# A change to a kernel

A Trainium2 kernel in raw Bass. Each change is traced through the code before it is run; then its result is given, and at the end why.

## The inputs

From the reference program:

~~~python
kernel_name = 'mk_conv_seq_d2_conv_nchw384_r4_2826e3'
~~~

The reference program's inputs, by name, type and shape:

~~~text
x: float32 [16, 96, 56, 56]
L0_conv_dw_w: float32 [96, 1, 7, 7]
L0_conv_dw_b: float32 [96]
L0_conv_ln_w: float32 [96]
L0_conv_ln_b: float32 [96]
L0_conv_w1: float32 [96, 384]
L0_conv_b1: float32 [384]
L0_conv_grn_gamma: float32 [384]
L0_conv_grn_beta: float32 [384]
L0_conv_w2: float32 [384, 96]
L0_conv_b2: float32 [96]
L1_conv_weight: float32 [96, 1, 3, 3]
L1_conv_bias: float32 [96]
~~~

## The kernel

This version passes the check below.

~~~python
from contextlib import ExitStack
import numpy as np
import concourse.bass as bass
from concourse import mybir
ALU = mybir.AluOpType
ACT = mybir.ActivationFunctionType
AX = mybir.AxisListType
F32 = mybir.dt.float32
F32R = mybir.dt.float32r
BF16 = mybir.dt.bfloat16
I32 = mybir.dt.int32
U32 = mybir.dt.uint32
NIMG, C, H, W = 16, 96, 56, 56
HID = 4 * C
HW = H * W
PAIR = 2 * W
NPAIR = H // 2
JP = NPAIR + 1
CB = 4
RUN = 4 * W
NRUN = H // 4
CR = CB * NRUN
CM = 2 * CR
NI2 = NIMG // 2
IG = 4
G = NIMG // IG
NBATCH = C // CB
NBODY = NBATCH // 2
HALO = 2
SLOTS = NPAIR + 2 * HALO
NPIX = NIMG * NPAIR
NCOL = NIMG * JP
LSTEP = 64
TW = 2 * LSTEP
LPAD = LSTEP
CH = 448
NCH = HW // CH
MT = HID // 128
FIX = 65536.0
AHEAD = ((0, 1), (2,), (3,), ())
LN_EPS = 1e-6
GRN_EPS = 1e-6
SQ_SPLIT = 4
SQ_WIDE = SQ_SPLIT * CH
Z_USES = ((NCH + 1) // 2, NCH // 2)
LEAD = 2
BLEAD = 1
def need(eng, sem, value):
    if isinstance(value, int) and value <= 0:
        return
    eng.wait_ge(sem, value)
def forwards(v, n):
    (part, (bank, _), (step, _)) = v.ap
    return bass.AP(tensor=v.tensor, offset=v.offset + LSTEP - 1,
                   ap=[part, [LSTEP, n], [bank, 2], [-1, W]])
def z_slot(p, t):
    return 2 * p + t % 2
def build(nc, x, dw_w, dw_b, ln_w, ln_b, w1, b1, grn_gamma, grn_beta, w2, b2, cw, cb, out):
    y_dram = nc.dram_tensor("y_scratch", (NIMG, C, H, W), F32)
    z_dram = nc.dram_tensor("z_scratch", (NIMG, C, H, W), F32)
    st_dram = nc.dram_tensor("stats_scratch", (2, NIMG, HW), F32)
    KA, KC = 4, 2
    lines_a = nc.dram_tensor("lines_a", (LPAD + C * TW * KA + TW + LPAD,), F32)
    lines_c = nc.dram_tensor("lines_c", (LPAD + C * TW * KC + TW + LPAD,), F32)
    with ExitStack() as ctx:
        def sb(name, shape, dt=F32):
            return ctx.enter_context(nc.sbuf_tensor(name, shape, dt))
        def sem(name):
            return ctx.enter_context(nc.semaphore(name))
        ident = sb("ident", [128, 128])
        ones = sb("ones", [128, 128])
        pick = sb("pick", [2, C], F32R)
        halves = sb("halves", [128, MT])
        bias_a = sb("bias_a", [TW, C])
        bias_c = sb("bias_c", [TW, C])
        rk = sb("rk", [TW, C])
        ck = sb("ck", [TW, C])
        w1h = sb("w1h", [C, HID], F32R)
        w1l = sb("w1l", [C, HID], F32R)
        b1t = sb("b1t", [128, MT])
        b1g = sb("b1g", [128, MT])
        w2r = sb("w2r", [128, MT, C])
        w2s = sb("w2s", [128, 2, MT, C])
        gam = sb("gam", [128, MT])
        bet = sb("bet", [128, MT])
        lnw = sb("lnw", [C, 1])
        lnb = sb("lnb", [C, 1])
        b2c = sb("b2c", [C, 1])
        cvec = sb("cvec", [C, 1])
        ss = sb("ss", [128, 2, MT, 2])
        ss3 = sb("ss3", [128, MT])
        gx = sb("gx", [128, MT])
        gsum = sb("gsum", [128, 1])
        gden = sb("gden", [128, 1])
        grec = sb("grec", [128, 1])
        gnx = sb("gnx", [128, MT])
        gsc = sb("gsc", [128, MT])
        ARENA, ARENA_R = 28672, 18816
        arena = sb("arena", [128, ARENA])
        arena_r = sb("arena_r", [128, ARENA_R], F32R)
        class Carve:
            def __init__(self, region, limit):
                self.region, self.limit, self.at = region, limit, 0
            def __call__(self, parts, *dims):
                size = int(np.prod(dims))
                v = self.region[0:parts, self.at:self.at + size]
                self.at += size
                assert self.at <= self.limit, self.at
                if len(dims) > 1:
                    names = "abcdef"[:len(dims)]
                    v = v.rearrange(f"p ({' '.join(names)}) -> p {' '.join(names)}",
                                    **{n: d for n, d in zip(names[1:], dims[1:])})
                return v
        conv, conv_r = Carve(arena, ARENA), Carve(arena_r, ARENA_R)
        xin = conv(CM, 2, NI2, RUN)
        toep = conv(PAIR, 2, CB, KA * TW)
        toep_h = conv_r(PAIR, 2, CB, KA * TW)
        toep_l = conv_r(PAIR, 2, CB, KA * TW)
        xt_h = conv_r(PAIR, 2, CB, SLOTS, NIMG)
        xt_l = conv_r(PAIR, 2, CB, SLOTS, NIMG)
        yt = conv(TW, 2, NI2, 2, 2, CB * NRUN)
        ost = conv(CM, 2, NI2, RUN)
        mean = conv(TW, NPIX)
        m2 = conv(TW, NPIX)
        dev = conv(TW, NPIX)
        dsq = conv(TW, 2, NPIX)
        rstd = conv(TW, NPIX)
        var = conv(TW, NPIX)
        root = conv(TW, NPIX)
        rstd_in = conv(TW, NPIX)
        res1 = conv(IG * NPAIR, G * PAIR)
        wa = conv(C, 49)
        wc = conv(C, 9)
        wc1 = conv(C, 9)
        wc2 = conv(C, 9)
        wc3 = conv(C, 9)
        la = conv(C, KA * TW)
        lc = conv(C, KC * TW)
        w1r = conv(C, HID)
        w1g = conv(C, HID)
        zrow = conv(1, TW + LPAD)
        bq = [conv(TW, C) for _ in range(3)]
        stb = conv_r(IG * NPAIR, 2, G * PAIR)
        mlp, mlp_r = Carve(arena, ARENA), Carve(arena_r, ARENA_R)
        yraw = mlp_r(C, 2, HW).bitcast(F32)
        rows = mlp_r(2, 2, HW)
        yh = mlp_r(C, HW)
        yl = mlp_r(C, HW)
        ct = mlp(C, 2, CH)
        xr = mlp(C, HW)
        hid = mlp(128, 2, MT, HW)
        vt = mlp(C, 2, CH)
        rt = mlp(C, 2, CH).bitcast(I32)
        dt = mlp(C, 2, CH)
        zt = mlp(C, 4, CH)
        sqd = mlp(128, SQ_WIDE // 2).bitcast(BF16)
        BANK = 512
        psum = ctx.enter_context(nc.psum_tensor("psum", [128, 8, BANK], F32))
        bank = [psum[:, i, :] for i in range(8)]
        p_in, p_conv = bank[0:2], bank[2:4]
        p_back = [psum[:, 4:6, :], psum[:, 6:8, :]]
        p_stat = psum[:, 0:2, :]
        p_h, p_rstd, p_o = bank[0:3], bank[3:5], bank[6:8]
        p_grn = [b[:, CH:CH + MT] for b in p_o]
        small_in = sem("small_in")
        dw_in = sem("dw_in")
        consts = sem("consts")
        prep = sem("prep")
        dve_chain = sem("dve_chain")
        halo = sem("halo")
        lines_made = sem("lines_made")
        lines_out = sem("lines_out")
        w1_made = sem("w1_made")
        b1_mm = sem("b1_mm")
        b1_made = sem("b1_made")
        stages = {k: {n: sem(f"{k}_{n}") for n in ("x0", "x1", "t0", "t1", "st0", "st1", "th", "tl", "tin", "xh", "xt",
                                                   "conv", "yt", "back", "out")} for k in "ac"}
        wel = sem("wel")
        m2_done = sem("m2_done")
        var_ready = sem("var_ready")
        root_ready = sem("root_ready")
        stat_in = sem("stat_in")
        stat_t = sem("stat_t")
        stat_split = sem("stat_split")
        stat_out = sem("stat_out")
        y_in = [sem("y_in0"), sem("y_in1")]
        x_in = [sem(f"x_in{t}") for t in range(NCH)]
        r_in = [sem("r_in0"), sem("r_in1")]
        bc_done = sem("bc_done")
        scale_done = sem("scale_done")
        yh_ready = sem("yh_ready")
        yn_ready = sem("yn_ready")
        xc_ready = sem("xc_ready")
        h_done = sem("h_done")
        gelu_done = sem("gelu_done")
        sq_act = sem("sq_act")
        ss_ready = sem("ss_ready")
        gx_ready = sem("gx_ready")
        gsum_done = sem("gsum_done")
        grn_step = sem("grn_step")
        w2_ready = sem("w2_ready")
        o_done = sem("o_done")
        v_ready = sem("v_ready")
        r_ready = sem("r_ready")
        d_ready = sem("d_ready")
        z_ready = sem("z_ready")
        z_out = [sem(f"z_out{i}") for i in range(4)]
        def tile_group(v, p, s, h):
            return v[:, p, :, HALO + h:HALO + NPAIR:2, IG * s:IG * s + IG].rearrange("p c m i -> p i c m")
        def bank_group(s, h):
            return p_in[s % 2][0:PAIR, IG * CR * h:IG * CR * (h + 1)].rearrange("p (i c m) -> p i c m", i=IG, c=CB)
        def rows_group(p, s):
            i = IG // 2 * s
            return ost[:, p, i:i + IG // 2, :].rearrange("p i (n r w) -> p (i n) r w", r=2, w=W)
        def bodies(eng, body, peeled=1):
            for it in range(peeled):
                body(it, it == 0, False)
            with eng.Fori(peeled, NBODY - 1) as it:
                body(it, False, False)
            body(NBODY - 1, False, True)
        def steps(eng, step):
            step(0, 0)
            step(1, 1)
            step(2, 0)
            with eng.Fori(1, (NIMG - 2) // 2) as q:
                step(2 * q + 1, 1)
                step(2 * q + 2, 0)
            step(NIMG - 1, 1)
            step(NIMG, 0)
        x_v = x.rearrange("b c h w -> b c (h w)")
        y_v = y_dram.ap().rearrange("b c h w -> b c (h w)")
        z_v = z_dram.ap().rearrange("b c h w -> b c (h w)")
        out_v = out.rearrange("b c h w -> b c (h w)")
        NSMALL = 11
        block = ctx.enter_context(nc.Block())
        @block.sync
        def _(sp):
            def load_rows(S, src, b, s):
                rows_of = src.rearrange("(i g) c (m t) -> g (c m) i t", g=2, t=RUN)
                for g in range(2):
                    sp.dma_start(xin[CR * g:CR * g + CR, s, :, :], rows_of[g][bass.ds(b * CR, CR)]).then_inc(S[f"x{s}"], 16)
            sp.dma_start(wa, dw_w.rearrange("c o h w -> c (o h w)")).then_inc(dw_in, 16)
            load_rows(stages["a"], x_v, 0, 0)
            for dst, src in ((wc, cw.rearrange("c o h w -> c (o h w)")),
                             (bias_a[:, :], dw_b.rearrange("(o c) -> o c", o=1).to_broadcast([TW, C])),
                             (bq[0], cb.rearrange("(o c) -> o c", o=1).to_broadcast([TW, C])),
                             (w1r, w1),
                             (b1t[:, :], b1.rearrange("(t p) -> p t", p=128)),
                             (w2r[:, :, :], w2.rearrange("(t p) c -> p t c", p=128)),
                             (gam[:, :], grn_gamma.rearrange("(t p) -> p t", p=128)),
                             (bet[:, :], grn_beta.rearrange("(t p) -> p t", p=128)),
                             (lnw[:, :], ln_w.rearrange("(p o) -> p o", o=1)),
                             (lnb[:, :], ln_b.rearrange("(p o) -> p o", o=1)),
                             (b2c[:, :], b2.rearrange("(p o) -> p o", o=1))):
                sp.dma_start(dst, src, allow_slow_non_contiguous=True).then_inc(small_in, 16)
            def store_lines(lines, made, kt):
                end = LPAD + C * TW * kt
                sp.dma_start(lines.ap()[LPAD:end].rearrange("(c n) -> c n", c=C), made).then_inc(lines_out, 16)
                sp.dma_start(lines.ap()[0:LPAD].rearrange("(o n) -> o n", o=1), zrow[:, 0:LPAD]).then_inc(lines_out, 16)
                sp.dma_start(lines.ap()[end:end + TW + LPAD].rearrange("(o n) -> o n", o=1), zrow).then_inc(lines_out, 16)
            sp.wait_ge(lines_made, 1)
            store_lines(lines_a, la, KA)
            sp.wait_ge(lines_out, 3 * 16)
            def load_tables(S, lines, kt, buf, b, s):
                for r in range(2):
                    shifted = bass.AP(tensor=lines, offset=b * (CB * kt * TW) + LPAD + r * LSTEP - (LSTEP - 1),
                                      ap=[[1, W], [kt * TW, CB], [1, kt * TW]])
                    sp.dma_start(buf[W * r:W * r + W, s, :, 0:kt * TW], shifted).then_inc(S[f"t{s}"], 16)
            def tables_a(b, s):
                need(sp, stages["a"]["tl"], CB * (b - 1))
                load_tables(stages["a"], lines_a, KA, toep, b, s)
            def tables_c(b, s):
                need(sp, stages["c"]["conv"], CB * (b - 1))
                load_tables(stages["c"], lines_c, KC, toep_h.bitcast(F32), b, s)
            def conv_transfers(S, src, dst, tables, ahead):
                runs_of = dst.rearrange("(i g) c (m t) -> g (c m) i t", g=2, t=RUN)
                def store(b, s):
                    sp.wait_ge(S["out"], G * b + G)
                    for g in range(2):
                        sp.dma_start(runs_of[g][bass.ds(b * CR, CR)], ost[CR * g:CR * g + CR, s, :, :]).then_inc(S[f"st{s}"], 16)
                def body(it, first, last):
                    for s in range(2):
                        b = 2 * it + s
                        if not (last and s == 1):
                            need(sp, S["tin"], G * b)
                            load_rows(S, src, b + 1, 1 - s)
                            if ahead:
                                tables(b + 1, 1 - s)
                        if not ahead:
                            tables(b, s)
                        if not (isinstance(b, int) and b < 3):
                            store(b - 3, 1 - s)
                bodies(sp, body, 2)
                for b in range(NBATCH - 3, NBATCH):
                    store(b, b % 2)
            tables_a(0, 0)
            conv_transfers(stages["a"], x_v, y_v, tables_a, True)
            sp.wait_ge(lines_made, 2)
            store_lines(lines_c, lc, KC)
            for s in range(2):
                sp.wait_ge(stages["a"][f"st{s}"], 32 * NBODY)
            sp.wait_ge(lines_out, 6 * 16)
            def load_y(i, p):
                need(sp, scale_done, NCH * (i - 1))
                sp.dma_start(yraw[:, p, :], y_v[i]).then_inc(y_in[p], 16)
            def load_stats(i, p):
                need(sp, bc_done, NCH * (i - 1))
                sp.dma_start(rows[:, p, :].bitcast(F32), st_dram.ap().rearrange("q i t -> i q t")[i]).then_inc(r_in[p], 16)
            def load_x(i, t):
                need(sp, v_ready, NCH * (i - 1) + t + 1)
                sp.dma_start(xr[:, CH * t:CH * t + CH], x_v[i][:, CH * t:CH * t + CH]).then_inc(x_in[t], 16)
            def store_z(i, p, t):
                sp.wait_ge(z_ready, NCH * i + t + 1)
                sp.dma_start(z_v[i][:, CH * t:CH * t + CH], zt[:, z_slot(p, t), :]).then_inc(z_out[z_slot(p, t)], 16)
            def step(i, p, more_y=True, more_x=True):
                if more_y:
                    load_y(i + 2, p)
                    load_stats(i + 2, p)
                for t in range(NCH):
                    store_z(i - 1, 1 - p, t)
                    if more_x:
                        load_x(i, t)
            load_y(0, 0)
            load_y(1, 1)
            sp.wait_ge(wel, 3 * C)
            for t in range(NCH):
                load_x(0, t)
            sp.wait_ge(stat_split, 1)
            sp.dma_start(st_dram.ap().rearrange("q (g i) (m t) -> (i m) (q g) t", i=IG, t=PAIR),
                         stb.rearrange("p q (g t) -> p (q g) t", g=G).bitcast(F32)).then_inc(stat_out, 16)
            sp.wait_ge(stat_out, 16)
            load_stats(0, 0)
            load_stats(1, 1)
            load_y(2, 0)
            load_stats(2, 0)
            step(1, 1)
            step(2, 0)
            with sp.Fori(1, (NIMG - 4) // 2) as q:
                step(2 * q + 1, 1)
                step(2 * q + 2, 0)
            step(NIMG - 3, 1)
            step(NIMG - 2, 0, more_y=False)
            step(NIMG - 1, 1, more_y=False)
            step(NIMG, 0, more_y=False, more_x=False)
            for k in range(4):
                sp.wait_ge(z_out[k], 16 * Z_USES[k % 2] * NIMG // 2)
            load_rows(stages["c"], z_v, 0, 0)
            sp.wait_ge(halo, 2)
            conv_transfers(stages["c"], z_v, out_v, tables_c, False)
            for s in range(2):
                sp.wait_ge(stages["c"][f"st{s}"], 32 * NBODY)
        @block.gpsimd
        def _(pool):
            pool.memset(ident[:, :], 0.0).then_inc(prep, 1)
            pool.iota(rk[:, :].bitcast(I32), pattern=[[1, C]], base=1, channel_multiplier=0).then_inc(prep, 1)
            pool.memset(ones[:, :], 1.0).then_inc(consts, 1)
            pool.memset(pick[:, :].bitcast(F32), 1.0).then_inc(consts, 1)
            pool.memset(halves[:, :], 0.5).then_inc(consts, 1)
            pool.wait_ge(prep, 2)
            pool.affine_select(out=ident[:, :], in_=ident[:, :], compare_op=ALU.not_equal, fill=1.0,
                               base=0, pattern=[[-1, 128]], channel_multiplier=1).then_inc(consts, 1)
            A = stages["a"]
            pool.wait_ge(halo, 1)
            def table_low(b, s, p):
                pool.wait_ge(A["th"], CB * b + s + 1)
                need(pool, A["conv"], CB * (b - 2) + s + 1)
                pool.tensor_tensor(toep_l[:, p, s, :], toep[:, p, s, :], toep_h[:, p, s, :].bitcast(F32), ALU.subtract).then_inc(A["tl"], 1)
            for s in range(CB):
                table_low(0, s, 0)
            def add(it, first, last):
                for k in range(2 * CB):
                    p, s = divmod(k, CB)
                    b = 2 * it + p
                    n = CB * b + s
                    if not (last and p == 1):
                        for q in AHEAD[s]:
                            table_low(b + 1, q, 1 - p)
                    pool.wait_ge(wel, 3 * n + 3)
                    need(pool, m2_done, n)
                    pool.tensor_tensor(m2, m2, dsq[:, k % 2, :], ALU.add).then_inc(m2_done, 1)
            bodies(pool, add)
            pool.wait_ge(stages["a"]["conv"], C)
            def low(i, p, t):
                n = NCH * i + t
                pool.wait_ge(yh_ready, n + 1)
                need(pool, h_done, MT * (n + 1 - NCH))
                pool.tensor_tensor(yl[:, CH * t:CH * t + CH], ct[:, (t + p) % 2, :], yh[:, CH * t:CH * t + CH].bitcast(F32),
                                   ALU.subtract).then_inc(yn_ready, 1)
            def step(i, p):
                fixed = isinstance(i, int)
                for t in range(NCH):
                    if t == NCH - 1 and not (fixed and i == NIMG):
                        pool.wait_ge(ss_ready, i + 1)
                        pool.tensor_tensor(gx[:, :], ss3[:, :], halves[:, :], ALU.pow).then_inc(gx_ready, 1)
                    if not (fixed and i >= NIMG - 1):
                        low(i + 1, 1 - p, t)
            for t in range(NCH):
                low(0, 0, t)
            steps(pool, step)
        @block.tensor
        def _(pe):
            pe.wait_ge(consts, 4)
            def bias_products():
                pe.wait_ge(small_in, 16 * NSMALL)
                pe.wait_ge(w1_made, 1)
                for t in range(MT):
                    nc.tensor.matmul(bank[6][:, t:t + 1], w1r[:, 128 * t:128 * t + 128], lnb[:, :], start=True, stop=True)
                nc.tensor.matmul(bank[6][0:C, LSTEP:LSTEP + HID], ones[0:C, 0:C], w1g, start=True, stop=True)
                for t in range(MT):
                    mm = nc.tensor.matmul(bank[7][0:C, 0:1], w2r[:, t, :], bet[:, t:t + 1], start=(t == 0), stop=(t == MT - 1))
                mm.then_inc(b1_mm, 1)
            def conv_stage(S, kt, slot0, parts, between=None):
                def tin(b, s, p):
                    n = G * b + s
                    if s == 0:
                        pe.wait_ge(S[f"x{p}"], 16 * (b - p) + 32)
                    need(pe, S["xt"], n - 1)
                    for h in range(2):
                        for i in range(IG // 2):
                            at = CM * (IG // 2 * h + i)
                            mm = nc.tensor.transpose(p_in[s % 2][0:PAIR, at:at + CM],
                                                     xin[:, p, IG // 2 * s + i, PAIR * h:PAIR * h + PAIR], ident[0:CM, 0:CM])
                    mm.then_inc(S["tin"], 1)
                def convolve(b, s, p, then_back):
                    n = CB * b + s
                    if s == 0:
                        if S is stages["a"]:
                            pe.wait_ge(S["tl"], CB * b + CB)
                        else:
                            pe.wait_ge(S[f"t{p}"], 16 * (b - p) + 32)
                        pe.wait_ge(S["xt"], G * b + G)
                    need(pe, S["yt"], n - 1)
                    todo = [(k, w, v) for k in range(kt) for w, v in parts]
                    for n, (k, w, v) in enumerate(todo):
                        if then_back and n == len(todo) - 1:
                            back_waits(b - 1, s)
                        mm = nc.tensor.matmul(p_conv[s % 2][:, 0:NCOL], w[:, p, s, TW * k:TW * k + TW],
                                              v[:, p, s, slot0 + k:slot0 + k + JP, :].rearrange("p j i -> p (j i)"),
                                              start=(n == 0), stop=(n == len(todo) - 1))
                    mm.then_inc(S["conv"], 1)
                def back_waits(b, s):
                    if s == 0:
                        pe.wait_ge(S["yt"], CB * b + CB)
                    need(pe, S["out"], G * b + s - 1)
                    if between and isinstance(b, int) and (b, s) == (0, 1):
                        pe.wait_ge(b1_made, 2)
                def back(b, s, p):
                    for n in range(IG):
                        i, h = divmod(n, 2)
                        i += IG // 2 * s
                        for r in range(2):
                            q = LSTEP * (1 - r)
                            mm = nc.tensor.transpose(p_back[s % 2][0:CM, 1 - r, LSTEP * n:LSTEP * n + LSTEP],
                                                     yt[q:q + LSTEP, p, i, (h + 1 - r) % 2].rearrange("p g m -> p (g m)"),
                                                     ident[q:q + LSTEP, q:q + LSTEP])
                    mm.then_inc(S["back"], 1)
                for s in range(G):
                    tin(0, s, 0)
                def body(it, first, last):
                    for p in range(2):
                        b = 2 * it + p
                        if between and first and p == 1:
                            between()
                        for s in range(G):
                            if not (last and p == 1):
                                for q in AHEAD[s]:
                                    tin(b + 1, q, 1 - p)
                            convolve(b, s, p, not (first and p == 0))
                            if not (first and p == 0):
                                back(b - 1, s, 1 - p)
                bodies(pe, body)
                for s in range(G):
                    back_waits(NBATCH - 1, s)
                    back(NBATCH - 1, s, 1)
            conv_stage(stages["a"], KA, 0, ((toep_h, xt_h), (toep_h, xt_l), (toep_l, xt_h)), bias_products)
            pe.wait_ge(stages["a"]["out"], C)
            pe.wait_ge(stat_in, 1)
            for g in range(G):
                for r in range(2):
                    a = LSTEP * (1 - r)
                    mm = nc.tensor.transpose(p_stat[0:IG * NPAIR, 1 - r, LSTEP * g:LSTEP * g + LSTEP],
                                             rstd_in[a:a + LSTEP, IG * NPAIR * g:IG * NPAIR * (g + 1)], ident[a:a + LSTEP, a:a + LSTEP])
            mm.then_inc(stat_t, 1)
            pe.wait_ge(stat_split, 1)
            def bcast(i, p, t):
                if t == 0:
                    pe.wait_ge(r_in[p], 8 * (i - p) + 16)
                need(pe, scale_done, NCH * i + t - 1)
                nc.tensor.matmul(p_rstd[(t + p) % 2][0:C, 0:CH], pick[:, :], rows[:, p, CH * t:CH * t + CH], start=True, stop=True).then_inc(bc_done, 1)
            def up(i, p, t):
                pe.wait_ge(yn_ready, NCH * i + t + 1)
                for m in range(MT):
                    need(pe, gelu_done, MT * (NCH * i + t) + m + 1 - MT)
                    w, cols = slice(128 * m, 128 * m + 128), slice(CH * t, CH * t + CH)
                    nc.tensor.matmul(p_h[m][:, 0:CH], w1h[:, w], yh[:, cols], start=True, stop=False)
                    nc.tensor.matmul(p_h[m][:, 0:CH], w1h[:, w], yl[:, cols], start=False, stop=False)
                    nc.tensor.matmul(p_h[m][:, 0:CH], w1l[:, w], yh[:, cols], start=False, stop=True).then_inc(h_done, 1)
            def down(i, p, t):
                if t == 0:
                    pe.wait_ge(w2_ready, i + 1)
                need(pe, v_ready, NCH * i + t - 1)
                k = (t + p) % 2
                for m in range(MT):
                    mm = nc.tensor.matmul(p_o[k][0:C, 0:CH], w2s[:, p, m, :], hid[:, p, m, CH * t:CH * t + CH],
                                          start=(m == 0), stop=(m == MT - 1))
                mm.then_inc(o_done, 1)
            def step(i, p):
                fixed = isinstance(i, int)
                head, tail = fixed and i == 0, fixed and i == NIMG
                ahead = not (fixed and i >= NIMG - 1)
                for t in range(NCH + LEAD):
                    if head and t < NCH - 1:
                        bcast(0, 0, t + 1)
                    if t < NCH and not tail:
                        up(i, p, t)
                    if t == 0 and not head:
                        pe.wait_ge(gx_ready, i)
                        need(pe, v_ready, NCH * (i - 1) - 1)
                        nc.tensor.matmul(p_grn[1 - p], ones[:, :], gx[:, :], start=True, stop=True).then_inc(gsum_done, 1)
                    if t >= LEAD and not head:
                        down(i - 1, 1 - p, t - LEAD)
                    if 0 <= t - BLEAD < NCH and ahead and not head:
                        bcast(i + 1, 1 - p, t - BLEAD)
                if head:
                    for t in range(NCH):
                        bcast(1, 1, t)
            bcast(0, 0, 0)
            steps(pe, step)
            pe.wait_ge(v_ready, NCH * NIMG)
            conv_stage(stages["c"], KC, 1, ((toep_h, xt_h), (toep_h, xt_l)))
        @block.scalar
        def _(act):
            act.wait_ge(small_in, 16 * NSMALL)
            act.wait_ge(halo, 1)
            def conv_stage(S, bias, scale, rows_too):
                def xt_copy(b, s, p):
                    act.wait_ge(S["tin"], G * b + s + 1)
                    if s == 0:
                        need(act, S["conv"], CB * (b - 1))
                    for h in range(2):
                        ins = nc.scalar.activation(tile_group(xt_h, p, s, h), bank_group(s, h), ACT.Identity)
                    ins.then_inc(S["xh"], 1)
                def yt_copy(b, s, p):
                    n = CB * b + s
                    act.wait_ge(S["conv"], n + 1)
                    if s == 0:
                        need(act, S["back"], G * (b - 1))
                    if S is stages["a"]:
                        need(act, wel, 3 * (n - 2 * CB) + 1)
                    cols = p_conv[s % 2][:, 0:NCOL].rearrange("p (j i g) -> p i g j", i=NI2, g=2)
                    to = yt[:, p].rearrange("p i q g (c m) -> p q i g c m", c=CB)[:, :, :, :, s, :]
                    for part, q, shift in ((slice(0, TW), 1, 0), (slice(0, LSTEP), 0, 0), (slice(LSTEP, TW), 0, 1)):
                        j = q + 2 * shift
                        ins = nc.scalar.activation(to[part, q], cols[part, :, :, j:j + 2 * NRUN - 1:2], ACT.Identity,
                                                   bias=bias[part, bass.ds(n, 1)], scale=scale)
                    ins.then_inc(S["yt"], 1)
                def out_copy(b, s, p):
                    act.wait_ge(S["back"], G * b + s + 1)
                    if s == 0:
                        need(act, S[f"st{p}"], 16 * (b - p))
                    nc.scalar.activation(rows_group(p, s), forwards(p_back[s % 2][0:CM], IG), ACT.Identity).then_inc(S["out"], 1)
                def table_high(b, s, p):
                    if s == 0:
                        act.wait_ge(S[f"t{p}"], 16 * (b - p) + 32)
                    need(act, S["conv"], CB * (b - 2) + s + 1)
                    nc.scalar.activation(toep_h[:, p, s, :], toep[:, p, s, :], ACT.Identity).then_inc(S["th"], 1)
                for s in range(G):
                    xt_copy(0, s, 0)
                if rows_too:
                    for s in range(CB):
                        table_high(0, s, 0)
                def body(it, first, last):
                    for p in range(2):
                        b = 2 * it + p
                        for s in range(G):
                            if not (last and p == 1):
                                for q in AHEAD[s]:
                                    xt_copy(b + 1, q, 1 - p)
                                    if rows_too:
                                        table_high(b + 1, q, 1 - p)
                            yt_copy(b, s, p)
                            if rows_too and not (first and p == 0):
                                out_copy(b - 1, s, 1 - p)
                bodies(act, body)
                if rows_too:
                    for s in range(G):
                        out_copy(NBATCH - 1, s, 1)
            conv_stage(stages["a"], bias_a, 1.0, True)
            def squares(i, p, m, part):
                t0, t1 = ((0, SQ_SPLIT), (SQ_SPLIT, NCH))[part]
                act.wait_ge(gelu_done, MT * (NCH * i + t1 - 1) + m + 1)
                need(act, sq_act, 2 * MT * i + MT * part + m)
                nc.scalar.activation(sqd[:, 0:CH * (t1 - t0)], hid[:, p, m, CH * t0:CH * t1], ACT.Square,
                                     accum_out=ss[:, p, m, part:part + 1]).then_inc(sq_act, 1)
            def with_constant(i, t):
                cols = slice(CH * t, CH * t + CH)
                act.wait_ge(x_in[t], 16 * i + 16)
                nc.scalar.activation(xr[:, cols], xr[:, cols], ACT.Identity, bias=cvec[:, 0:1], scale=FIX).then_inc(xc_ready, 1)
            act.wait_ge(var_ready, 1)
            nc.scalar.activation(root, var, ACT.Sqrt).then_inc(root_ready, 1)
            def step(i, p):
                fixed = isinstance(i, int)
                tail = fixed and i == NIMG
                need(act, o_done, NCH * (i - 1))
                for t in range(NCH):
                    if not (fixed and i == 0):
                        with_constant(i - 1, t)
                    if tail:
                        continue
                    for m in range(MT):
                        n = MT * (NCH * i + t) + m
                        act.wait_ge(h_done, n + 1)
                        nc.scalar.activation(hid[:, p, m, CH * t:CH * t + CH], p_h[m][:, 0:CH], ACT.Gelu, bias=b1g[:, m:m + 1]).then_inc(gelu_done, 1)
                    if SQ_SPLIT <= t:
                        squares(i, p, t - SQ_SPLIT, 0)
                if not tail:
                    for m in range(MT):
                        squares(i, p, m, 1)
            steps(act, step)
            act.wait_ge(halo, 2)
            conv_stage(stages["c"], bias_c, -1.0 / FIX, False)
        @block.vector
        def _(dve):
            chain = [0]
            def link(ins):
                chain[0] += 1
                ins.then_inc(dve_chain, 1)
                dve.wait_ge(dve_chain, chain[0])
            def clear_halos():
                for v in (xt_h, xt_l):
                    for slots in (slice(0, HALO), slice(HALO + NPAIR, SLOTS)):
                        ins = dve.memset(v[:, :, :, slots, :].bitcast(F32), 0.0)
                return ins
            link(clear_halos())
            dve.memset(mean, 0.0)
            dve.memset(m2, 0.0)
            dve.memset(la, 0.0)
            dve.memset(zrow, 0.0)
            link(dve.memset(lc, 0.0))
            dve.sem_inc(halo, 1)
            dve.wait_ge(prep, 2)
            link(dve.tensor_copy(ck[:, :], rk[:, :].bitcast(I32)))
            link(dve.reciprocal(rk[:, :], ck[:, :]))
            link(dve.tensor_scalar(ck[:, :], rk[:, :], -1.0, 1.0, ALU.mult, ALU.add))
            dve.wait_ge(dw_in, 16)
            for dy in range(7):
                for dx in range(7):
                    at = (dy + 1) * LSTEP + dx - 3
                    ins = dve.tensor_copy(la[:, at:at + 1], wa[:, 7 * dy + dx:7 * dy + dx + 1])
            link(ins)
            dve.sem_inc(lines_made, 1)
            def setup():
                dve.wait_ge(small_in, 16 * NSMALL)
                link(dve.tensor_scalar(wc1.bitcast(U32), wc.bitcast(U32), 0x7FFFFFFF, None, ALU.bitwise_and))
                link(dve.tensor_scalar(wc1, wc1, 2.0 ** -14, 1.0, ALU.max, ALU.min))
                link(dve.tensor_scalar(wc2.bitcast(U32), wc.bitcast(U32), 0x80000000, None, ALU.bitwise_and))
                link(dve.tensor_tensor(wc1.bitcast(U32), wc1.bitcast(U32), wc2.bitcast(U32), ALU.bitwise_or))
                link(dve.tensor_scalar(wc2, wc, 0.0, None, ALU.not_equal))
                link(dve.tensor_tensor(wc1, wc1, wc2, ALU.mult))
                link(dve.tensor_tensor(wc1, wc1, wc, ALU.subtract))
                link(dve.tensor_tensor(wc1, wc1, wc, ALU.add))
                link(dve.tensor_scalar(wc2, wc1, float(np.sqrt(2.0)), None, ALU.mult))
                link(dve.tensor_scalar(wc3.bitcast(U32), wc2.bitcast(U32), 0xFF800000, None, ALU.bitwise_and))
                link(dve.tensor_tensor(wc3, wc3, wc1, ALU.subtract))
                link(dve.tensor_tensor(wc3, wc3, wc1, ALU.add))
                for dy in range(3):
                    for dx in range(3):
                        at = (dy + 1) * LSTEP + dx - 1
                        ins = dve.tensor_copy(lc[:, at:at + 1], wc3[:, 3 * dy + dx:3 * dy + dx + 1])
                link(ins)
                dve.sem_inc(lines_made, 1)
                link(dve.tensor_scalar(bq[1], bq[0], FIX, FIX * 32767.0, ALU.mult, ALU.min))
                link(dve.tensor_scalar(bq[1], bq[1], -FIX * 32768.0, None, ALU.max))
                link(dve.tensor_copy(bq[2].bitcast(I32), bq[1]))
                link(dve.tensor_tensor(bq[1], bq[1], bq[2].bitcast(I32), ALU.subtract))
                link(dve.scalar_tensor_tensor(out=bq[1], in0=bq[1], scalar=0.0, in1=bq[2].bitcast(I32), op0=ALU.is_lt, op1=ALU.subtract))
                link(dve.scalar_tensor_tensor(out=bq[1], in0=bq[1], scalar=-1.0 / FIX, in1=bq[0], op0=ALU.mult, op1=ALU.subtract))
                link(dve.tensor_tensor(bias_c[:, :], bq[1], bq[0], ALU.add))
                dve.tensor_scalar(w1g, w1r, lnw[:, 0:1], None, ALU.mult).then_inc(w1_made, 1)
            def finish_setup():
                dve.wait_ge(b1_mm, 1)
                dve.tensor_tensor(b1g[:, :], bank[6][:, 0:MT], b1t[:, :], ALU.add)
                link(dve.scalar_tensor_tensor(out=w1g, in0=bank[6][0:C, LSTEP:LSTEP + HID], scalar=-1.0 / C, in1=w1g, op0=ALU.mult, op1=ALU.add))
                link(dve.tensor_copy(w1h[:, :], w1g))
                dve.tensor_tensor(w1l[:, :], w1g, w1h[:, :].bitcast(F32), ALU.subtract).then_inc(b1_made, 1)
                link(dve.tensor_tensor(cvec[:, :], bank[7][0:C, 0:1], b2c[:, :], ALU.add))
                dve.tensor_scalar(cvec[:, :], cvec[:, :], FIX, None, ALU.mult).then_inc(b1_made, 1)
            A = stages["a"]
            def runs(v):
                return v.rearrange("p (a m) -> p a m", m=NRUN)
            def low_part(S, b, s, p):
                n = G * b + s
                dve.wait_ge(S["xh"], n + 1)
                for h in range(2):
                    ins = dve.tensor_tensor(tile_group(xt_l, p, s, h), bank_group(s, h), tile_group(xt_h, p, s, h).bitcast(F32), ALU.subtract)
                ins.then_inc(S["xt"], 1)
            def conv_stage(S, update, first_thing=None, between=None):
                for s in range(G):
                    low_part(S, 0, s, 0)
                if first_thing:
                    first_thing()
                def body(it, first, last):
                    for p in range(2):
                        b = 2 * it + p
                        if between and first and p == 1:
                            between()
                        for s in range(G):
                            if not (last and p == 1):
                                for q in AHEAD[s]:
                                    low_part(S, b + 1, q, 1 - p)
                            update(b, s, p)
                bodies(dve, body)
            def update(b, s, p):
                n = CB * b + s
                dve.wait_ge(A["yt"], n + 1)
                need(dve, wel, 3 * n)
                dve.tensor_tensor(runs(dev), yt[:, p].rearrange("p i q g (c m) -> p (i q g) c m", c=CB)[:, :, s], runs(mean), ALU.subtract).then_inc(wel, 1)
                dve.wait_ge(wel, 3 * n + 1)
                dve.scalar_tensor_tensor(out=mean, in0=dev, scalar=rk[:, bass.ds(n, 1)], in1=mean, op0=ALU.mult, op1=ALU.add).then_inc(wel, 1)
                need(dve, m2_done, n - 1)
                dve.scalar_tensor_tensor(out=dsq[:, s % 2, :], in0=dev, scalar=ck[:, bass.ds(n, 1)], in1=dev, op0=ALU.mult, op1=ALU.mult).then_inc(wel, 1)
            conv_stage(A, update, setup, finish_setup)
            dve.wait_ge(wel, 3 * C)
            dve.wait_ge(m2_done, C)
            dve.tensor_scalar(var, m2, 1.0 / C, LN_EPS, ALU.mult, ALU.add).then_inc(var_ready, 1)
            def in_order(to, v):
                to = to.rearrange("p (i g m h) -> p h i g m", i=NI2, g=2, h=2)
                v = v.rearrange("p (i q g m) -> p q i g m", i=NI2, q=2, g=2)
                for second in range(2):
                    part = slice(LSTEP * second, LSTEP * second + LSTEP)
                    for h in range(2):
                        ins = dve.tensor_copy(to[part, h], v[part, (h + second) % 2])
                return ins
            dve.wait_ge(root_ready, 1)
            link(dve.reciprocal(rstd, root))
            link(dve.tensor_tensor(dsq[:, 0, :], rstd, rstd, ALU.mult))
            link(dve.tensor_tensor(dsq[:, 0, :], dsq[:, 0, :], var, ALU.mult))
            link(dve.tensor_scalar(dsq[:, 0, :], dsq[:, 0, :], -0.5, 1.5, ALU.mult, ALU.add))
            link(dve.tensor_tensor(rstd, rstd, dsq[:, 0, :], ALU.mult))
            in_order(rstd_in, rstd).then_inc(stat_in, 1)
            dve.wait_ge(stat_t, 1)
            link(dve.tensor_copy(res1.rearrange("p (g h w) -> p g h w", g=G, h=2), forwards(p_stat[0:IG * NPAIR], G)))
            link(dve.tensor_copy(stb[:, 0, :], res1))
            dve.tensor_tensor(stb[:, 1, :], res1, stb[:, 0, :].bitcast(F32), ALU.subtract).then_inc(stat_split, 1)
            def scale(i, p, t):
                dve.wait_ge(bc_done, NCH * i + t + 1)
                if t == 0:
                    dve.wait_ge(y_in[p], 8 * (i - p) + 16)
                need(dve, yn_ready, NCH * i + t - 1)
                k = (t + p) % 2
                dve.tensor_tensor(ct[:, k, :], yraw[:, p, CH * t:CH * t + CH], p_rstd[k][0:C, 0:CH], ALU.mult).then_inc(scale_done, 1)
            def high(i, p, t):
                dve.wait_ge(scale_done, NCH * i + t + 1)
                need(dve, h_done, MT * (NCH * (i - 1) + t + 1))
                dve.tensor_copy(yh[:, CH * t:CH * t + CH], ct[:, (t + p) % 2, :]).then_inc(yh_ready, 1)
            def normalise(i, p, t):
                for stage in (scale, high):
                    stage(i, p, t)
            def grn_sums(i, p):
                dve.wait_ge(sq_act, 2 * MT * (i + 1))
                dve.tensor_reduce(ss3[:, :], ss[:, p, :, :], AX.X, ALU.add).then_inc(ss_ready, 1)
            def grn_scale(i, p):
                n = 5 * i
                dve.wait_ge(gsum_done, i + 1)
                dve.tensor_reduce(gsum[:, :], p_grn[p], AX.X, ALU.add).then_inc(grn_step, 1)
                dve.wait_ge(grn_step, n + 1)
                dve.tensor_scalar(gden[:, :], gsum[:, :], 1.0 / HID, GRN_EPS, ALU.mult, ALU.add).then_inc(grn_step, 1)
                dve.wait_ge(grn_step, n + 2)
                dve.reciprocal(grec[:, :], gden[:, :]).then_inc(grn_step, 1)
                dve.wait_ge(grn_step, n + 3)
                dve.scalar_tensor_tensor(out=gnx[:, :], in0=gx[:, :], scalar=grec[:, 0:1], in1=gam[:, :], op0=ALU.mult, op1=ALU.mult).then_inc(grn_step, 1)
                dve.wait_ge(grn_step, n + 4)
                dve.tensor_scalar(gsc[:, :], gnx[:, :], FIX, FIX, ALU.mult, ALU.add).then_inc(grn_step, 1)
                dve.wait_ge(grn_step, n + 5)
                for m in range(MT):
                    ins = dve.tensor_scalar(w2s[:, p, m, :], w2r[:, m, :], gsc[:, m:m + 1], None, ALU.mult)
                ins.then_inc(w2_ready, 1)
            def residual(i, p, t):
                n = NCH * i + t
                dve.wait_ge(o_done, n + 1)
                dve.wait_ge(xc_ready, n + 1)
                dve.tensor_tensor(vt[:, (t + p) % 2, :], xr[:, CH * t:CH * t + CH], p_o[(t + p) % 2][0:C, 0:CH], ALU.add).then_inc(v_ready, 1)
            def nearest(i, p, t):
                k = (t + p) % 2
                dve.wait_ge(v_ready, NCH * i + t + 1)
                dve.tensor_scalar(rt[:, k, :], vt[:, k, :], -FIX * 32768.0, FIX * 32767.0, ALU.max, ALU.min).then_inc(r_ready, 1)
            def above(i, p, t):
                k = (t + p) % 2
                dve.wait_ge(r_ready, NCH * i + t + 1)
                dve.tensor_tensor(dt[:, k, :], vt[:, k, :], rt[:, k, :], ALU.subtract).then_inc(d_ready, 1)
            def floor_of(i, p, t):
                k = (t + p) % 2
                dve.wait_ge(d_ready, NCH * i + t + 1)
                need(dve, z_out[z_slot(p, t)], 8 * Z_USES[t % 2] * (i - p) + 16 * (t // 2))
                dve.scalar_tensor_tensor(out=zt[:, z_slot(p, t), :], in0=dt[:, k, :], scalar=0.0, in1=rt[:, k, :],
                                         op0=ALU.is_lt, op1=ALU.subtract).then_inc(z_ready, 1)
            def step(i, p):
                fixed = isinstance(i, int)
                head, tail = fixed and i == 0, fixed and i == NIMG
                ahead = not (fixed and i >= NIMG - 1)
                if head:
                    for t in range(1, NCH):
                        normalise(0, 0, t)
                    for t in range(NCH):
                        if t == NCH - 1:
                            grn_sums(i, p)
                        normalise(1, 1, t)
                    return
                grn_scale(i - 1, 1 - p)
                if not (fixed and i == 1):
                    for stage in (residual, nearest, above, floor_of):
                        stage(i - 2, p, NCH - 1)
                for t in range(NCH):
                    if t == NCH - 1 and not tail:
                        grn_sums(i, p)
                    for norm, rnd in ((scale, residual), (high, nearest), (None, above), (None, floor_of)):
                        if norm and ahead:
                            norm(i + 1, 1 - p, t)
                        if t > 0:
                            rnd(i - 1, 1 - p, t - 1)
                if tail:
                    for stage in (residual, nearest, above, floor_of):
                        stage(i - 1, 1 - p, NCH - 1)
            normalise(0, 0, 0)
            steps(dve, step)
            dve.wait_ge(z_ready, NCH * NIMG)
            dve.wait_ge(sq_act, 2 * MT * NIMG)
            link(clear_halos())
            dve.sem_inc(halo, 1)
            S = stages["c"]
            def out_copy(b, s, p):
                dve.wait_ge(S["back"], G * b + s + 1)
                if s == 0:
                    need(dve, S[f"st{p}"], 16 * (b - p))
                dve.tensor_copy(rows_group(p, s), forwards(p_back[s % 2][0:CM], IG)).then_inc(S["out"], 1)
            def last_batch(b, s, p):
                if not (isinstance(b, int) and b == 0):
                    out_copy(b - 1, s, 1 - p)
            conv_stage(S, last_batch)
            for s in range(G):
                out_copy(NBATCH - 1, s, 1)
_INS = ["x", "L0_conv_dw_w", "L0_conv_dw_b", "L0_conv_ln_w", "L0_conv_ln_b", "L0_conv_w1", "L0_conv_b1",
        "L0_conv_grn_gamma", "L0_conv_grn_beta", "L0_conv_w2", "L0_conv_b2", "L1_conv_weight", "L1_conv_bias"]
def kernel(**inputs):
    import numpy as _np
    import concourse.bacc as _bacc
    from concourse import mybir as _mybir
    from concourse.bass_utils import run_bass_kernel_spmd as _run
    nc = _bacc.Bacc("TRN2", target_bir_lowering=False, num_devices=1)
    arrays, args = {}, []
    for name in _INS:
        a = _np.ascontiguousarray(inputs[name])
        arrays[f"in_{name}_dram"] = a
        args.append(nc.dram_tensor(f"in_{name}_dram", a.shape, _mybir.dt.from_np(a.dtype), kind="ExternalInput").ap())
    args.append(nc.dram_tensor("out_0_dram", (NIMG, C, H, W), F32, kind="ExternalOutput").ap())
    build(nc, *args)
    r = _run(nc, [arrays], core_ids=[0])
    return r.results[0]["out_0_dram"]
~~~

## The check

Each version is built for the chip and then run in the instruction-level simulator with its race detector on. The run must end, and the outputs must be finite and agree with the reference within bounds. A version can fail by a data race, a semaphore race, a deadlock, NaN or inf, wrong values, a read of memory that it has not written, or a refusal by the build. The simulator fills memory that was never written with NaN and refuses most reads of bytes that still belong to an earlier tile. The race detector takes semaphore waits and drains, with what follows from them, as order. Queue order serves between TensorE's matmuls and transposes, except in the row-tile case below; on another engine it does not order a compute instruction's write after an earlier compute instruction's read, whatever the distance. It also counts as data races, when nothing orders them, two engines on one PSUM bank and 32-partition quadrant, reads included; two matmuls from different row tiles of one tiling mode into one bank and quadrant; and two Pool instructions in which different Q7 cores both read or both write the same 16 partitions, the cores being counted from each operand's start partition. A wait on an engine's compute instruction covers its earlier compute instructions. Most reads of SBUF or PSUM bytes last written under another tensor's name are refused, padding included.

## Change 1, to the kernel above

~~~diff
--- before.py
+++ after.py
@@ -69,7 +69,7 @@
             return ctx.enter_context(nc.semaphore(name))
         ident = sb("ident", [128, 128])
         ones = sb("ones", [128, 128])
-        pick = sb("pick", [2, C], F32R)
+        pick = sb("pick", [C + 2, C], F32R)
         halves = sb("halves", [128, MT])
         bias_a = sb("bias_a", [TW, C])
         bias_c = sb("bias_c", [TW, C])
@@ -142,8 +142,8 @@
         bq = [conv(TW, C) for _ in range(3)]
         stb = conv_r(IG * NPAIR, 2, G * PAIR)
         mlp, mlp_r = Carve(arena, ARENA), Carve(arena_r, ARENA_R)
-        yraw = mlp_r(C, 2, HW).bitcast(F32)
-        rows = mlp_r(2, 2, HW)
+        ywide = mlp_r(C + 2, 2, HW)
+        yraw, rows = ywide[0:C].bitcast(F32), ywide[C:C + 2].bitcast(F32)
         yh = mlp_r(C, HW)
         yl = mlp_r(C, HW)
         ct = mlp(C, 2, CH)
@@ -304,8 +304,8 @@
                 need(sp, scale_done, NCH * (i - 1))
                 sp.dma_start(yraw[:, p, :], y_v[i]).then_inc(y_in[p], 16)
             def load_stats(i, p):
-                need(sp, bc_done, NCH * (i - 1))
-                sp.dma_start(rows[:, p, :].bitcast(F32), st_dram.ap().rearrange("q i t -> i q t")[i]).then_inc(r_in[p], 16)
+                need(sp, scale_done, NCH * (i - 1))
+                sp.dma_start(rows[:, p, :], st_dram.ap().rearrange("q i t -> i q t")[i]).then_inc(r_in[p], 16)
             def load_x(i, t):
                 need(sp, v_ready, NCH * (i - 1) + t + 1)
                 sp.dma_start(xr[:, CH * t:CH * t + CH], x_v[i][:, CH * t:CH * t + CH]).then_inc(x_in[t], 16)
@@ -325,12 +325,6 @@
             sp.wait_ge(wel, 3 * C)
             for t in range(NCH):
                 load_x(0, t)
-            sp.wait_ge(stat_split, 1)
-            sp.dma_start(st_dram.ap().rearrange("q (g i) (m t) -> (i m) (q g) t", i=IG, t=PAIR),
-                         stb.rearrange("p q (g t) -> p (q g) t", g=G).bitcast(F32)).then_inc(stat_out, 16)
-            sp.wait_ge(stat_out, 16)
-            load_stats(0, 0)
-            load_stats(1, 1)
             load_y(2, 0)
             load_stats(2, 0)
             step(1, 1)
@@ -354,9 +348,10 @@
             pool.memset(ident[:, :], 0.0).then_inc(prep, 1)
             pool.iota(rk[:, :].bitcast(I32), pattern=[[1, C]], base=1, channel_multiplier=0).then_inc(prep, 1)
             pool.memset(ones[:, :], 1.0).then_inc(consts, 1)
-            pool.memset(pick[:, :].bitcast(F32), 1.0).then_inc(consts, 1)
+            pool.memset(pick[:, :].bitcast(F32), 0.0).then_inc(prep, 1)
             pool.memset(halves[:, :], 0.5).then_inc(consts, 1)
-            pool.wait_ge(prep, 2)
+            pool.wait_ge(prep, 3)
+            pool.memset(pick[C:C + 2, :].bitcast(F32), 1.0).then_inc(consts, 1)
             pool.affine_select(out=ident[:, :], in_=ident[:, :], compare_op=ALU.not_equal, fill=1.0,
                                base=0, pattern=[[-1, 128]], channel_multiplier=1).then_inc(consts, 1)
             A = stages["a"]
@@ -485,8 +480,9 @@
             def bcast(i, p, t):
                 if t == 0:
                     pe.wait_ge(r_in[p], 8 * (i - p) + 16)
+                    pe.wait_ge(y_in[p], 8 * (i - p) + 16)
                 need(pe, scale_done, NCH * i + t - 1)
-                nc.tensor.matmul(p_rstd[(t + p) % 2][0:C, 0:CH], pick[:, :], rows[:, p, CH * t:CH * t + CH], start=True, stop=True).then_inc(bc_done, 1)
+                nc.tensor.matmul(p_rstd[(t + p) % 2][0:C, 0:CH], pick[:, :], ywide[:, p, CH * t:CH * t + CH], start=True, stop=True).then_inc(bc_done, 1)
             def up(i, p, t):
                 pe.wait_ge(yn_ready, NCH * i + t + 1)
                 for m in range(MT):
@@ -598,6 +594,12 @@
                 nc.scalar.activation(xr[:, cols], xr[:, cols], ACT.Identity, bias=cvec[:, 0:1], scale=FIX).then_inc(xc_ready, 1)
             act.wait_ge(var_ready, 1)
             nc.scalar.activation(root, var, ACT.Sqrt).then_inc(root_ready, 1)
+            act.wait_ge(stat_split, 1)
+            act.dma_start(st_dram.ap().rearrange("q (g i) (m t) -> (i m) (q g) t", i=IG, t=PAIR),
+                          stb.rearrange("p q (g t) -> p (q g) t", g=G).bitcast(F32)).then_inc(stat_out, 16)
+            act.wait_ge(stat_out, 16)
+            for p in range(2):
+                act.dma_start(rows[:, p, :], st_dram.ap().rearrange("q i t -> i q t")[p]).then_inc(r_in[p], 16)
             def step(i, p):
                 fixed = isinstance(i, int)
                 tail = fixed and i == NIMG
~~~

### Trace

1. The hunks in order.
- `pick` grows from [2, 96] to [98, 96], F32R.
- `ywide` [98, 2, 3136] replaces the two carves; `yraw` is partitions 0-95, `rows` is partitions 96-97 of the same columns. `yh` and `yl` move down in `arena_r`.
- `load_stats` waits on `scale_done` instead of `bc_done`.
- The `st_dram` store and `load_stats(0, 0)`, `load_stats(1, 1)` leave SP, with the waits on `stat_split` and `stat_out`.
- Pool zeroes `pick` (now `prep`), waits `prep >= 3`, sets rows 96-97 to 1.0 (`consts`).
- `bcast` adds a `y_in[p]` wait and contracts over 98 partitions of `ywide`.
- ACT takes the `st_dram` store and the two first `rows` loads.

2. Layout of `arena_r` in columns, with HW = 3136.
- MLP phase: `ywide` 0..6272, `yh` 6272..9408, `yl` 9408..12544; limit 18816, so it fits. Before, `yh` began at 12544.
- Conv phase: `toep_h` 2·4·512 = 4096 (0..4096), `toep_l` 4096..8192, `xt_h` 2·4·32·16 = 4096 (8192..12288), `xt_l` 12288..16384, `stb` 2·4·112 = 896 (16384..17280).
- Does the `stb` store collide with the new `yh`, `yl` or `rows`? All end by 12544, below 16384. No overlap.
- `pick` keeps 384 bytes per partition.

3. `prep` now has three increments: `ident` memset, `iota` into `rk`, `pick` memset. Pool waits for 3, which needs all of them. DVE keeps `dve.wait_ge(prep, 2)` before reading `rk`. Can 2 be reached without the `iota`? The increments come from one engine's queue; the Trainium skill, "GPSIMD Engine Reference", says an instruction completes only when all eight cores are done, and the same skill gives each Q7 core a strict FIFO. The third instruction therefore cannot complete on all cores before the second has. Value 2 means the `iota`. This wait is sound.

4. `consts` counts `ones`, `halves`, the 1.0 memset and `affine_select`: four, matching `pe.wait_ge(consts, 4)`. The 1.0 memset writes `pick[96:98]`, starting on quadrant boundary 96. Counted from its start partition it is core 0, while the zero memset wrote those partitions with core 6. Are they ordered? `pool.wait_ge(prep, 3)` stands between them. `affine_select` touches only `ident`. Settled by that wait.

5. The new matmul: lhsT `pick` [98, 96], rhs `ywide[:, p, chunk]` [98, 448], both F32R, both from partition 0, output [96, 448] fp32 in bank 3 or 4, inside one 512-column bank. The result is 0·y summed over 96 rows plus hi + lo from rows 96-97. `y` is finite conv output, so the zeros contribute nothing and the value is unchanged. All 98 rows must be written first: `y_in[p] >= 8*(i-p)+16` gives 16 for i = 0 and 1, 32 for i = 2, 128 for i = 15 (p = 1), equal to the count of `load_y` on that slot; `r_in[p]` has the same counts, the first 16 now from ACT. The bytes are all written under `arena_r`.

6. PE now reads `yraw`. Can `load_y(i+2, p)` overwrite it early? `load_y(2, 0)` waits `scale_done >= 7`. The seventh `scale` (image 0, t = 6) waited `bc_done >= 7`, so all seven `bcast` of image 0 completed. Middle trip: `load_y(8, 0)` waits 49, behind `bc_done >= 49`, the last chunk of image 6. Last: `load_y(15, 1)` waits 98, the end of image 13. The same chain covers `load_stats`, whose new wait implies the old `bc_done` value.

7. ACT's store. It follows `act.wait_ge(stat_split, 1)`, which DVE raises on the write of `stb[:, 1, :]` after a linked write of `stb[:, 0, :]`. Is there a cycle? `stat_split` needs `root_ready`, raised by the Sqrt just above on ACT, then `stat_in`, `stat_t`; PE's `stages["a"]["out"] >= 96` comes from ACT's earlier `out_copy`. None needs a later ACT instruction. Both sides are fp32, so no cast is asked of HWDGE. The loads follow `act.wait_ge(stat_out, 16)`, the full count.

8. ACT's loads write partitions 96-97, columns 0..6272, formerly `toep_h` and part of `toep_l` (112 partitions). The last readers are PE's stage-a matmuls; `stat_t` comes from a later PE instruction and leads to `stat_split`. The writers on ACT and Pool precede those matmuls through `th` and `tl`. Ordered.

9. SP lost the waits on `stat_split` and `stat_out`. What relied on them?
- `load_stats(2, 0)` reads `st_dram`: it waits `scale_done >= 7`, behind `bc_done`, behind `r_in[0] >= 16`, which is ACT's load issued after `stat_out >= 16`. The read follows the store.
- `r_in[0]` has two issuers. SP's increment comes after `scale_done >= 7`, hence after PE's wait for 16 passed. `r_in[1]`: `load_stats(3, 1)` waits 14, after `bcast(1, 1, 0)`. Each wait has a single way to be met.
- `y_in[0]`: `load_y(2, 0)` is issued after `scale_done >= 7`, after both PE's and DVE's waits for 16.
- `load_x(0, t)` stood before the removed block and keeps `wel >= 288`.

10. `yh` and `yl` now alias `toep_l` (6272..8192), `xt_h` and the start of `xt_l`. First write of `yh`: `high(0, 0, 0)` on DVE after `scale_done >= 1`, behind PE's `bcast`, later than every stage-a matmul. DVE's own `low_part` reads of `xt_h` are covered by `xt`, which PE waited on. Pool's `low` waits `conv >= 96` and `yh_ready`. Both writes land after the old users.

11. Return to stage c. `clear_halos` writes `xt_h` and `xt_l`, over `yh` (from 8192) and `yl`. It follows `z_ready >= 112` and `sq_act >= 96`; `sq_act` is behind `gelu_done` and `h_done` for image 15, the last PE reads of `yh` and `yl`, which waited `yn_ready` from Pool. `tables_c` writes columns 0..4096 over `ywide` and ACT's `xt_copy` writes `xt_h`, both after `halo >= 2`. The last `bcast` and `scale` precede `h_done` of image 15. The halos are rewritten to zero, so stale `yh` values are not used.

12. Bank use. `p_rstd[(t+p)%2]` keeps `need(pe, scale_done, NCH*i+t-1)`. Do row tiles change? The operand went from 2 rows to 98, both from partition 0; banks 3 and 4 take only `bcast` outputs in this phase, and earlier users of bank 3 and 4 were drained by `yt` and `out >= 96`.

13. Weighing. No fault is certain on any schedule. The riskiest new access is PE's read of all 98 partitions of `ywide` against the reload of the slot, closed by `need(sp, scale_done, NCH * (i - 1))` with `dve.wait_ge(bc_done, NCH * i + t + 1)`. The residual risks are `dve.wait_ge(prep, 2)` with a third increment following unordered, and the 98-row F32R operand at build, on which the Trainium skill does not say more. The forecast is a pass.

Verdict before the run: it passes the check (chance of passing: 80 in 100).

### Result

The version failed with a data race.

~~~text
RaceCondition: Serialization hazard (Pool instruction with Q7 core 6 writing SBUF partitions 96-111 then Pool instruction with Q7 core 0 writing SBUF partitions 96-111): the earlier instruction is Pool instruction #10 and engine Pool is only synchronized with Pool instructions through #9 when the current instruction issues; two Q7 cores both reading, or both writing, the same 16 SBUF partitions at the same time can corrupt data and hang the Pool engine (seen on trn2 hardware). Make the Pool engine wait for the earlier instruction's completion before it issues the current one.
Earlier instruction:
I-804 :  PL Memset out=[dt.float32@halves_set:[[3, 128], [1, 3]]] mode=Const constant=1056964608  update:S[consts]++1
Current instruction:
I-806 :  PL Memset wait:S[prep]>=3 out=[dt.float32@pick_set+9216:[[96, 2], [1, 96]]] mode=Const constant=1065353216  update:S[consts]++1
~~~

## Trying a fix

The message pairs I-804, instruction #10, `pool.memset(halves[:, :], 0.5)`, whose core 6 writes partitions 96-111, with I-806, `pool.memset(pick[C:C + 2, :]...)`, whose cores are counted from partition 96, so core 0 writes there. The added `pool.wait_ge(prep, 3)` ends at the zero memset of `pick`, #9; `halves` raises only `consts`, so it may still run. `affine_select`, issued with no wait after I-806, writes `ident` with core 6 and has the same slip. Another wait before I-806 would leave that second pair. The repair must keep one core on these partitions: fill all of `pick` with 1.0, then zero rows 0-95. Both memsets start at partition 0, as do Pool's other instructions, and the rows end the same.

~~~diff
--- before.py
+++ after.py
@@ -349,8 +349,8 @@
             pool.iota(rk[:, :].bitcast(I32), pattern=[[1, C]], base=1, channel_multiplier=0).then_inc(prep, 1)
             pool.memset(ones[:, :], 1.0).then_inc(consts, 1)
-            pool.memset(pick[:, :].bitcast(F32), 0.0).then_inc(prep, 1)
+            pool.memset(pick[:, :].bitcast(F32), 1.0).then_inc(prep, 1)
             pool.memset(halves[:, :], 0.5).then_inc(consts, 1)
             pool.wait_ge(prep, 3)
-            pool.memset(pick[C:C + 2, :].bitcast(F32), 1.0).then_inc(consts, 1)
+            pool.memset(pick[0:C, :].bitcast(F32), 0.0).then_inc(consts, 1)
             pool.affine_select(out=ident[:, :], in_=ident[:, :], compare_op=ALU.not_equal, fill=1.0,
                                base=0, pattern=[[-1, 128]], channel_multiplier=1).then_inc(consts, 1)
~~~

Core k now serves partitions 16k to 16k+15 in every Pool instruction, so neither `halves` nor `affine_select` can pair with another core. `prep >= 3` orders the overwrite of rows 0-95 after the full memset, and `consts` still reaches four. Space is unchanged. The remaining risk is a second fault hidden behind this early stop, in the ACT loads, the shared `r_in` semaphores or the 98-row product; the recounted waits close those, so a pass is likely. Chance of passing: 88 in 100.

The patched version passed the check.

The run confirms that the race on partitions 96-111 is gone and that nothing later fails the check; it was not run on a chip. The patch cures the fault: each of those partitions is always written by its own core, with no wait added. It gives up no part of the change. "The repair must keep one core on these partitions" was too strong: a wait that covers `halves` before I-806, with a second wait between I-806 and `affine_select`, would order both pairs too. That `affine_select` would have raced too is read from the code, since no run reached it alone.

## Why change 1 failed

The deciding rule is the check's: two Pool instructions in which different Q7 cores both read or both write the same 16 partitions race unless ordered, the cores being counted from each operand's start partition. Here both write. The tensors may differ. Before the change `pool.wait_ge(prep, 2)` did not cover `halves` either, and this rule asked for no wait: all Pool operands started at partition 0, so each core met only its own 16 partitions.

The message reports corruption and hangs on trn2.

The trace in hindsight. Step 4 had the right numbers, core 0 against core 6, but tested one pair, the two writes to `pick`, and closed with "Settled by that wait." It took only accesses to the same tensor to conflict, while the printed rule goes by partitions.

"`affine_select` touches only `ident`" errs the same way: the tensor is right, but the partitions are shared. That is likely a second race; no run showed it.

Step 13's "No fault is certain on any schedule" was therefore false. Its two residual risks, `dve.wait_ge(prep, 2)` and the 98-row operand, both remain in the patched version, which passes, so neither fails the check. The counts of steps 5 and 6, on which the new matmul and the slot's reload rest, hold on recount.

To carry over. When a change adds a Pool instruction whose operand starts at a partition other than 0, list every Pool instruction before and after it in which another core reads the 16 partitions that it reads, or writes those that it writes, in any tensor. Check that a wait or an explicit drain covers the last such instruction before it, and that one covers it before the next; or, where Pool's other operands start at partition 0, start the operand there too, so that the cores agree.
